# A change to a kernel

A Trainium2 kernel in raw Bass. Each change is traced through the code before it is run; then its result is given, and at the end why.

## The inputs

The reference program's inputs, by name, type and shape:

~~~text
x: float32 [4, 256, 128]
ctx_1024: float32 [4, 512, 128]
L0_attn_Wq: float32 [128, 128]
L0_attn_bq: float32 [128]
L0_attn_Wk: float32 [128, 128]
L0_attn_bk: float32 [128]
L0_attn_Wv: float32 [128, 128]
L0_attn_bv: float32 [128]
L0_attn_Wo: float32 [128, 128]
L0_attn_bo: float32 [128]
L0_xattn_Wq: float32 [128, 128]
L0_xattn_bq: float32 [128]
L0_xattn_Wk: float32 [128, 128]
L0_xattn_bk: float32 [128]
L0_xattn_Wv: float32 [128, 128]
L0_xattn_bv: float32 [128]
L0_ffn_Wr: float32 [8, 128]
L0_ffn_br: float32 [8]
L0_ffn_W1: float32 [8, 512, 128]
L0_ffn_b1: float32 [8, 512]
L0_ffn_W2: float32 [8, 128, 512]
L0_ffn_b2: float32 [8, 128]
~~~

## The kernel

This version passes the check below. Parts that the changes do not touch are left out, as marked.

~~~python
from contextlib import ExitStack
import concourse.bass as bass
from concourse import mybir
F32 = mybir.dt.float32
BF16 = mybir.dt.bfloat16
I32 = mybir.dt.int32
U32 = mybir.dt.uint32
ALU = mybir.AluOpType
ACT = mybir.ActivationFunctionType
AX = mybir.AxisListType
P = 128
B, S, D = 4, 256, 128
NT = S // P
TILES = B * NT
H = 16
DK = D // H
SK = 512
KT = SK // P
# ... lines 19 to 25 stand in the diff
REGION = B * S + P
ROWS = E * REGION + P
LATE = S // P + 1
XW = D + 4
NOBODY = 1 << 20
FT = (B * S - E) // P + E
FT_OFTEN = FT - 2
EBITS, EWORD = 3, 8
RBITS, RWORD = 7, 3
FTE = -(-FT // EWORD) * EWORD
FTR = -(-FT // RWORD) * RWORD
FTP = max(FTE, FTR)
assert E <= 1 << EBITS and ROWS // P <= 1 << RBITS
# ... lines 39 to 58 stand in the diff
         ("warm", -1, 6), ("norm2", -1, 0), ("x2t", -1, 0), ("warm", -1, 2), ("route", -1, 0),
         ("rank", -1, 0), ("warm", -1, 18)]
def schedule():
    out = list(START)
    for r in range(B):
        out += [(kind, r + rel, u) for kind, rel, u in ROUND if 0 <= r + rel < B and (r > 0 or rel >= 0)]
    return out + [(kind, B + rel, u) for kind, rel, u in CHAIN]
def expert_schedule(first, past):
    out = [("gather", first, 0)]
# ... lines 68 to 74 stand in the diff
    at = {"s": 0, "m": 0}
    out = {}
    for piece in order:
        for j, ring in enumerate(USES.get(piece[0], "")):
            out[(*piece, j)] = (at[ring] % 2, at[ring] // 2)
            at[ring] += 1
    return out
def decoder_kernel(nc, xtok, xT, ctxT, wts, cols, rows, w1T, w2T, b1c, b2r, tables, out):
    order = schedule()
    spans = [(0, FT_OFTEN), (FT_OFTEN, FT)]
    place = slots(order + expert_schedule(*spans[0]) + expert_schedule(*spans[1]))
    norm_at = {p: n + 1 for n, p in enumerate(q for q in order if q[0] in ("out", "cross"))}
    norms = len(norm_at)
# ... lines 88 to 94 stand in the diff
            return ctx.enter_context(nc.sbuf_tensor(name, shape, dt))
        def psum(name, cols_):
            return ctx.enter_context(nc.psum_tensor(name, [P, cols_], F32))
        def sem(name):
            return ctx.enter_context(nc.semaphore(name))
        w_sb = sb("w_sb", [P, 7 * D + E])
        cols_sb = sb("cols_sb", [P, 5])
        rows_sb = sb("rows_sb", [P, 2 * D + E])
        xT_sb = sb("xT_sb", [P, B * S])
        x_sb = sb("x_sb", [P, TILES, D])
        ctxT_sb = sb("ctxT_sb", [P, B * SK])
        w2_sb = sb("w2_sb", [P, E, FC, D])
        b1_sb = sb("b1_sb", [P, E * FC])
        b2_sb = sb("b2_sb", [P, E, D])
        tab_sb = sb("tab_sb", [P, NTAB])
        def W(i):
            return w_sb[:, i * D:(i + 1) * D] if i < WR else w_sb[:, WR * D:WR * D + E]
        def R(i):
            return rows_sb[:, i * D:(i + 1) * D] if i < BR else rows_sb[:, BR * D:BR * D + E]
        ident = sb("ident", [P, P])
        identb = sb("identb", [P, P], BF16)
        maskb = sb("maskb", [P, 4, P], BF16)
        before = sb("before", [P, P], BF16)
# ... lines 118 to 124 stand in the diff
        fills = tab_sb[0:1, S + 2 * E:S + 3 * E]
        lower = tab_sb[0:1, S + 3 * E:S + 3 * E + E * E].rearrange("p (a b) -> p a b", a=E)
# ... lines 127 to 137 stand in the diff
        es = sb("es", [P, EBUF, 1024])
        osb = sb("osb", [P, 4, S])
        rden = sb("rden", [P, NT, H])
        attn = sb("attn", [P, NT, D])
        attnT = sb("attnT", [P, S])
# ... lines 143 to 147 left out
        x1 = sb("x1", [P, TILES, D])
        x1T = sb("x1T", [P, S])
        q2T = sb("q2T", [P, S])
        k2T = sb("k2T", [P, KBUF, SK])
        v2 = sb("v2", [P, KBUF, KT, D])
        sc2 = sb("sc2", [P, KT, S])
        x2 = sb("x2", [P, TILES, XW])
# ... lines 155 to 158 left out
        hotb = sb("hotb", [P, TILES, E], BF16)
        slotf = sb("slotf", [P, NT])
        regionb = sb("regionb", [1, E], BF16)
        slot32 = sb("slot32", [P, TILES], I32)
# ... lines 163 to 176 left out
        room = es[:, :, :].rearrange("p k n -> p (k n)")
# ... lines 178 to 186 left out
        token_room = qx[:, :, :, :].rearrange("p b h t -> p (b h t)").bitcast(F32)
# ... lines 188 to 197 left out
        s_full = [sem(f"s_full{i}") for i in range(2)]
        s_free = [sem(f"s_free{i}") for i in range(2)]
        m_full = [sem(f"m_full{i}") for i in range(2)]
        m_free = [sem(f"m_free{i}") for i in range(2)]
# ... lines 202 to 225 stand in the diff
        pv_done = sem("pv_done")
        osb_ready = sem("osb_ready")
        turned = sem("turned")
        attn_ready = sem("attn_ready")
# ... lines 230 to 237 left out
        ld_b2 = sem("ld_b2")
        ld_tab = sem("ld_tab")
# ... lines 240 to 246 left out
        block = ctx.enter_context(nc.Block())
        def filled(eng, name, piece, j=0):
            slot, n = place[(*piece, j)]
            eng.wait_ge(ring[name][1][slot], n + 1)
            return ring[name][0][slot], ring[name][2][slot]
        def taken(eng, name, piece, j=0):
            slot, n = place[(*piece, j)]
            eng.wait_ge(ring[name][2][slot], n + 1)
        def vacant(pe, name, piece, j=0):
            slot, n = place[(*piece, j)]
            if n:
                pe.wait_ge(ring[name][2][slot], n)
            return ring[name][0][slot], ring[name][1][slot]
# ... lines 260 to 262 left out
                    for i in range(per_word)]
        def tile_experts(eng):
            return [e for k in range(FTE // EWORD) for e in word_values(eng, eword32, k, EBITS, EWORD, E - 1)]
        def tile_count(eng):
# ... lines 267 to 300 stand in the diff
                    sp.dma_start(w2_sb[:, e, :, :].rearrange("p c d -> p (c d)"), w2T[:, e * FC * D:(e + 1) * FC * D])\
                        .then_inc(ld_ffn, 16)
                if kind == "rank" and b == B - 2:
                    sp.wait_ge(ends_ready, 1)
                    for e in range(E):
                        row = sp.value_load(end32[0:1, e:e + 1], min_val=0, max_val=(E - 1) * REGION + (B - 1) * S)
                        sp.dma_start(sorted_dram[bass.ds(row, LATE * P), :].rearrange("(n p) w -> p n w", p=P),
                                     blank[:, :].unsqueeze(1).to_broadcast([P, LATE, XW])).then_inc(blanked, 16)
                if kind == "shift":
# ... lines 310 to 323 stand in the diff
                if i == len(experts):
                    experts.extend(word_values(sp, eword32, i // EWORD, EBITS, EWORD, E - 1))
                if i >= WBUF:
                    filled(sp, "s", ("up", i - WBUF, 0))
                sp.dma_start(w1_t[i % WBUF].rearrange("p (a f) -> p a f", a=1),
                             w1T.rearrange("p (e f) -> p e f", e=E)[:, bass.ds(experts[i], 1), :])\
                             .then_inc(w1_full[i % WBUF], 16)
            def load_tokens(i):
                if i == len(blocks):
                    blocks.extend(word_values(sp, rword32, i // RWORD, RBITS, RWORD, E * REGION // P))
                if i == 0:
                    sp.wait_ge(placed, 16 * TILES)
                sp.dma_start(xt[i], sorted_dram[bass.ds(blocks[i] * P, P), :]).then_inc(xt_full[i], 16)
            for i in range(2):
                load_w1(i)
            sp.wait_ge(table_ready, 2)
# ... lines 340 to 342 left out
                    load_w1(i + 2)
            with sp.If(tile_count(sp) > FT_OFTEN):
                for i in range(FT_OFTEN, FT):
                    load_w1(i)
# ... lines 347 to 353 stand in the diff
                ins.then_inc(signal, 1)
                pool.wait_ge(signal, signals[signal.name])
            own(pool.memset(ident[:, :], 0.0))
            own(pool.memset(maskb[:, :, :], 0.0))
            own(pool.affine_select(out=ident[:, :], in_=ident[:, :], compare_op=ALU.not_equal, fill=1.0, base=0,
                                   pattern=[[-1, P]], channel_multiplier=1))
# ... lines 360 to 387 stand in the diff
                    own(pool.tensor_tensor(rstd[:, k, :], var[:, k, :], mhalf[:, 0:NT], ALU.pow), rstd_ready)
                if kind == "rank":
                    if b == B - 1:
                        pool.wait_ge(blanked, 16 * (E + 1))
# ... lines 392 to 395 left out
            def write_tile(i):
                pool.wait_ge(yo_ready, i + 1)
                pool.indirect_dma_start(out=out, out_offset=bass.IndirectOffsetOnAxis(
                    ap=xt[i][:, D:D + 1].bitcast(I32), axis=0), in_=yo[i], in_offset=None,
                    bounds_check=B * S - 1, oob_is_err=False).then_inc(done, 16)
# ... lines 401 to 404 left out
            pool.wait_ge(table_ready, 1)
            count = tile_count(pool)
            write_tiles(*spans[0])
            with pool.If(count > FT_OFTEN):
# ... lines 409 to 434 stand in the diff
                    act.activation(vx[:, b % KBUF, :, :, 0:DK].rearrange("p t h d -> p (t h) d"),
                                   vp[:, 0:NT * D].rearrange("p (t h d) -> p (t h) d", t=NT, h=H), ACT.Copy)\
                                   .then_inc(free, 1)
                if kind == "ctx":
                    k2, free = filled(act, "m", piece, 0)
                    if b >= KBUF:
                        filled(act, "s", ("relu", b - KBUF, 0))
                    act.activation(k2T[:, b % KBUF, :], k2[:, :], ACT.Identity, bias=cols_sb[:, XBK:XBK + 1])\
                        .then_inc(free, 1)
                if kind == "shift":
                    mt, _f = filled(act, "m", piece)
                    if b >= 2:
                        act.wait_ge(shifted[b - 2][u], 32)
                    act.activation(mshift[:, b % 2, u, 0, :], mt[0:H, 0:P], ACT.Copy, scale=-1.0).then_inc(mhi_ready, 1)
                if kind == "exp":
                    sc, free = filled(act, "s", piece)
                    k = NU * b + u
# ... lines 452 to 458 stand in the diff
                        act.wait_ge(turned, b)
                    act.activation(osb[:, 0:2, :], ps_o[:, 0:512].rearrange("p (g q) -> p g q", g=2), ACT.Copy)
                    act.activation(osb[:, 2:4, :], ps_o[:, 512:1024].rearrange("p (g q) -> p g q", g=2),
                                   ACT.Copy).then_inc(osb_ready, 1)
                if kind == "back":
                    at, free = filled(act, "m", piece)
                    act.activation(attnT[:, :], at[:, 0:S], ACT.Identity, bias=cols_sb[:, BV:BV + 1]).then_inc(free, 1)
                if kind == "x1t":
                    at, free = filled(act, "m", piece)
                    act.activation(x1T[:, :], at[:, 0:S], ACT.Copy).then_inc(free, 1)
                if kind == "q2":
                    at, free = filled(act, "m", piece)
                    act.activation(q2T[:, :], at[:, 0:S], ACT.Identity, bias=cols_sb[:, XBQ:XBQ + 1]).then_inc(free, 1)
                if kind == "relu":
                    at, free = filled(act, "s", piece)
                    act.activation(sc2[:, :, :], at[:, :].rearrange("p (k q) -> p k q", k=KT), ACT.Relu)\
                        .then_inc(free, 1)
                if kind == "x2t":
                    at, free = filled(act, "m", piece)
                    act.activation(x2T[:, :], at[:, 0:S], ACT.Copy).then_inc(free, 1)
# ... lines 479 to 486 left out
            def tiles(first, past):
                for piece in expert_schedule(first, past):
# ... lines 489 to 491 left out
                    if kind == "gather":
                        at, free = filled(act, "m", piece)
                        if i >= 2:
                            filled(act, "s", ("up", i - 2, 0))
                        act.activation(xsT[i % 2], at[:, 0:P], ACT.Copy).then_inc(free, 1)
                    if kind == "up":
                        at, free = filled(act, "s", piece)
                        if i >= 2:
                            filled(act, "m", ("down", i - 2, 0))
                        for c in range(FC):
                            ins = act.activation(hT[i % 2][:, c * P:(c + 1) * P], at[:, c * P:(c + 1) * P], ACT.Relu,
                                                 bias=b1_sb[:, bass.ds(experts[i] * FC + c, 1)])
                        ins.then_inc(free, 1)
                for i in range(past - 3, past):
                    if i >= first:
                        deviation(i)
            tiles(*spans[0])
            with act.If(count > FT_OFTEN):
# ... lines 510 to 516 stand in the diff
            for piece in order:
# ... lines 518 to 529 stand in the diff
                if kind == "ctx":
                    pe.wait_ge(ld_ctx[2 * b // B], 16)
                    pe.wait_ge(ld_w, 16)
                    cT = ctxT_sb[:, b * SK:(b + 1) * SK]
                    k2, full = vacant(pe, "m", piece, 0)
                    pe.matmul(k2[:, :], W(XK), cT, start=True, stop=True).then_inc(full, 1)
                    v, full = vacant(pe, "m", piece, 1)
# ... lines 537 to 548 stand in the diff
                    hs = 512 // keys
                    for bank in range(2):
                        o = sc[:, bank * 512:(bank + 1) * 512].rearrange("p (h k) -> p h k", h=hs)
                        pe.matmul(o[:, :, t * P:keys], identb[:, :], maskb[:, 0:hs, :], start=True, stop=False,
# ... lines 553 to 559 stand in the diff
                    pe.wait_ge(attn_ready, B)
                    keep_warm(u)
                if kind == "shift":
                    for last in (NU // 2 * (u + 1) - 2, NU // 2 * (u + 1) - 1):
                        taken(pe, "s", ("max", b, last))
                    mt, full = vacant(pe, "m", piece)
                    pe.transpose(mt[0:H, 0:P], mx[:, b % 2, u * H // 2:(u + 1) * H // 2, :].rearrange("p h t -> p (h t)"),
                                 ident[:, :]).then_inc(full, 1)
# ... lines 568 to 585 stand in the diff
                        for j in range(4):
                            h = 4 * u + j
                            k, at = where(kt, h)
                            qs = S - kt * P
                            mm = pe.matmul(ps_o[VW * j:VW * (j + 1), u * S + kt * P:(u + 1) * S], vx[:, b % KBUF, kt, h, :],
                                           es[:, (NU * b + k) % EBUF, at:at + qs], start=(kt == 0), stop=(kt == 1))
                    mm.then_inc(pv_done, 1)
                if kind == "turn":
                    pe.wait_ge(osb_ready, b + 1)
                    for t in range(NT):
                        for g in range(4):
                            mm = pe.transpose(ps_o[:, t * 512 + g * P:t * 512 + (g + 1) * P],
                                              osb[:, g, t * P:(t + 1) * P], ident[:, :])
                    mm.then_inc(turned, 1)
                if kind == "back":
                    pe.wait_ge(attn_ready, b + 1)
                    at, full = vacant(pe, "m", piece)
                    for t in range(NT):
                        mm = pe.transpose(at[:, t * P:(t + 1) * P], attn[:, t, :], ident[:, :])
                    mm.then_inc(full, 1)
                if kind == "out":
                    taken(pe, "m", ("back", b, 0))
                    y, full = vacant(pe, "m", piece)
                    for t in range(NT):
                        mm = pe.matmul(y[:, t * D:(t + 1) * D], attnT[:, t * P:(t + 1) * P], W(WO), start=True, stop=True)
                    mm.then_inc(full, 1)
                if kind == "x1t":
                    pe.wait_ge(x1_ready, b + 1)
                    at, full = vacant(pe, "m", piece)
                    for t in range(NT):
                        mm = pe.transpose(at[:, t * P:(t + 1) * P], x1[:, b * NT + t, :], ident[:, :])
                    mm.then_inc(full, 1)
                if kind == "q2":
                    taken(pe, "m", ("x1t", b, 0))
                    at, full = vacant(pe, "m", piece)
                    pe.matmul(at[:, 0:S], W(XQ), x1T[:, :], start=True, stop=True).then_inc(full, 1)
                if kind == "relu":
                    taken(pe, "m", ("q2", b, 0))
                    taken(pe, "m", ("ctx", b, 0))
                    at, full = vacant(pe, "s", piece)
# ... lines 626 to 628 left out
                    mm.then_inc(full, 1)
                if kind == "cross":
# ... lines 631 to 637 left out
                    mm.then_inc(full, 1)
                if kind == "x2t":
# ... lines 640 to 643 left out
                    mm.then_inc(full, 1)
                if kind == "route":
# ... lines 646 to 650 left out
                    mm.then_inc(full, 1)
                if kind == "rank":
                    pe.wait_ge(hot_ready, b + 1)
                    if b == 0:
                        pe.wait_ge(consts, 2)
# ... lines 656 to 664 left out
                    mm.then_inc(full, 1)
# ... lines 666 to 670 left out
            def tiles(first, past):
                for piece in expert_schedule(first, past):
                    kind, i, _u = piece
                    if kind == "gather":
                        pe.wait_ge(xt_full[i], 16)
                        at, full = vacant(pe, "m", piece)
                        pe.transpose(at[:, 0:P], xt[i][:, 0:D], ident[:, :]).then_inc(full, 1)
                    if kind == "up":
                        pe.wait_ge(w1_full[i % WBUF], 16 * (i // WBUF + 1))
                        taken(pe, "m", ("gather", i, 0))
                        at, full = vacant(pe, "s", piece)
                        for c in range(FC):
                            mm = pe.matmul(at[:, c * P:(c + 1) * P], w1_t[i % WBUF][:, c * P:(c + 1) * P], xsT[i % 2],
                                           start=True, stop=True)
                        mm.then_inc(full, 1)
                    if kind == "down":
                        taken(pe, "s", ("up", i, 0))
                        at, full = vacant(pe, "m", piece)
                        w2 = w2_sb[:, bass.ds(experts[i], 1), :, :].rearrange("p a c d -> p (a c) d")
                        for c in range(FC):
                            mm = pe.matmul(at[:, 0:D], hT[i % 2][:, c * P:(c + 1) * P], w2[:, c, :],
                                           start=(c == 0), stop=(c == FC - 1))
                        mm.then_inc(full, 1)
# ... lines 694 to 697 left out
        def _(v):
            link = [0]
            def mark(ins):
                link[0] += 1
                ins.then_inc(dve, 1)
                return link[0]
            def own(ins):
                v.wait_ge(dve, mark(ins))
            def variance(k):
                for t in range(NT):
                    ins = v.bn_stats(stats[:, t, :], z[k][:, t, :])
                own(ins)
                for t in range(NT):
                    ins = v.bn_aggr(mv[:, k, t, :], stats[:, t, :])
                own(ins)
                v.tensor_scalar(var[:, k, :], mv[:, k, :, 1], EPS, None, ALU.add).then_inc(var_ready, 1)
            def normalise(k, dst, ready):
                for t in range(NT):
# ... lines 716 to 740 stand in the diff
                    if b >= KBUF:
                        filled(v, "m", ("cross", b - KBUF, 0))
                    v.tensor_tensor(v2[:, b % KBUF, :, :], vp[:, :].rearrange("p (k d) -> p k d", k=KT),
                                    R(XBV).unsqueeze(1).to_broadcast([P, KT, D]), ALU.add).then_inc(free, 1)
                if kind == "max":
                    sc, free = filled(v, "s", piece)
                    t, h0, n = max_unit(u)
                    if u == 0 and b >= 2:
                        filled(v, "m", ("shift", b - 2, 1))
                    v.tensor_reduce(mx[:, b % 2, h0:h0 + n, t], sc[:, :].rearrange("p (h k) -> p h k", h=n), AX.X,
                                    ALU.max).then_inc(free, 1)
                if kind == "shift":
                    mt, free = filled(v, "m", piece)
                    v.wait_ge(mhi_ready, 2 * b + u + 1)
                    v.scalar_tensor_tensor(out=mshift[:, b % 2, u, 1, :], in0=mt[0:H, 0:P], scalar=-1.0,
# ... lines 756 to 762 stand in the diff
                    e = es[:, (NU * b + u) % EBUF, :].rearrange("p (h q) -> p h q", h=nh)
                    v.scalar_tensor_tensor(out=e, in0=e, scalar=CEIL, in1=decay[:, 0:qs].unsqueeze(1).to_broadcast([P, nh, qs]),
                                           op0=ALU.min, op1=ALU.mult).then_inc(p_ready, 1)
                if kind == "turn":
                    v.wait_ge(turned, b + 1)
                    o = ps_o[:, :].rearrange("p (t h w) -> p t h w", t=NT, h=H)
                    if b:
                        filled(v, "m", ("back", b - 1, 0))
                    for t in range(NT):
                        ins = v.reciprocal(rden[:, t, :], o[:, t, :, DK])
                    own(ins)
                    for t in range(NT):
                        ins = v.tensor_tensor(attn[:, t, :].rearrange("p (h d) -> p h d", h=H), o[:, t, :, 0:DK],
                                              rden[:, t, :].unsqueeze(2).to_broadcast([P, H, DK]), ALU.mult)
                        if t == 0:
                            own(ins)
                    ins.then_inc(attn_ready, 1)
                if kind == "out":
                    y, free = filled(v, "m", piece)
                    v.wait_ge(residual_ready, 1)
                    if b:
                        v.wait_ge(x1_ready, b)
                    ins = v.tensor_tensor(z[0][:, :, :], y[:, 0:NT * D].rearrange("p (t d) -> p t d", t=NT),
                                          x_sb[:, b * NT:(b + 1) * NT, :], ALU.add)
                    ins.then_inc(free, 1)
                    taken(v, "m", piece)
# ... lines 789 to 792 left out
                if kind == "cross":
                    y, free = filled(v, "m", piece)
# ... lines 795 to 797 left out
                    ins = v.tensor_tensor(z[1][:, :, :], y[:, 0:NT * D].rearrange("p (t d) -> p t d", t=NT),
                                          x1[:, b * NT:(b + 1) * NT, :], ALU.add)
                    ins.then_inc(free, 1)
# ... lines 801 to 805 left out
                if kind == "route":
# ... lines 807 to 809 left out
                    v.tensor_tensor(lg[:, :, :], at[:, 0:NT * E].rearrange("p (t e) -> p t e", t=NT),
                                    R(BR).unsqueeze(1).to_broadcast([P, NT, E]), ALU.add).then_inc(free, 1)
# ... lines 812 to 821 left out
                if kind == "rank":
# ... lines 823 to 830 left out
                    v.tensor_copy(total[:, :], at[0:1, NT * E:(NT + 1) * E]).then_inc(free, 1)
# ... lines 832 to 854 left out
            v.wait_ge(ld_b2, 16)
# ... lines 856 to 866 left out
            def tiles(first, past):
                own(residual(first))
                for piece in expert_schedule(first, past):
                    kind, i, _u = piece
                    if kind == "down":
                        at, free = filled(v, "m", piece)
                        k = i % ZBUF
                        v.tensor_tensor(zt[k], at[:, 0:D], xres[i % 2], ALU.add).then_inc(free, 1)
# ... lines 875 to 877 left out
                        v.tensor_scalar(vart[:, k:k + 1], mvt[:, k, 1:2], EPS, None, ALU.add).then_inc(vart_ready, 1)
# ... lines 879 to 888 left out
NTAB = S + 3 * E + E * E + FTP * E + 2 * FTP
# ... lines 890 to 898 left out
    half, k = divmod(u, NU // 2)
# ... lines 900 to 904 left out
def kernel(**inputs):
# ... lines 906 to 925 left out
    for name, v in arrays.items():
        arrays[name] = np.ascontiguousarray(v)
        args.append(nc.dram_tensor(name, v.shape, mybir.dt.from_np(v.dtype), kind="ExternalInput").ap())
    args.append(nc.dram_tensor("out", (B * S, D), F32, kind="ExternalOutput").ap())
# ... lines 930 to 932 left out
~~~

## The check

Each version is built for the chip and then run in the instruction-level simulator with its race detector on. The run must end, and the outputs must be finite and agree with the reference within bounds. A version can fail by a data race, a semaphore race, a deadlock, NaN or inf, wrong values, a read of memory that it has not written, or a refusal by the build. The simulator fills memory that was never written with NaN and refuses most reads of bytes that still belong to an earlier tile.

## Change 1, to the kernel above

~~~diff
--- before.py
+++ after.py
@@ -19,7 +19,7 @@
 E, FF = 8, 512
 FC = FF // P
 PARTS = 3
-MROW = 96
+PAIRS = PARTS * PARTS * DK
 VW = 32
 EPS = 1e-5
 DECAY = 0.25
@@ -39,20 +39,21 @@
 WBUF = 6
 ZBUF = 4
 ONES2 = 0x3F803F80
+TCOLS = S + 2 * E
 SHUT = -1e30
 CEIL = 1e30
 UNITS = [(0, 0, 4), (0, 4, 4), (1, 0, 8), (0, 8, 4), (0, 12, 4), (1, 8, 8)]
 NU = len(UNITS)
 KBUF = 3
 EBUF = 7
-START = [("proj", 0, 0), ("proj", 1, 0), ("ctx", 0, 0), ("ctx", 1, 0), ("max", 0, 0), ("max", 0, 1),
-         ("max", 0, 2), ("max", 0, 3), ("max", 0, 4), ("max", 0, 5), ("shift", 0, 0), ("shift", 0, 1)]
+START = [("proj", 0, 0), ("proj", 1, 0), ("rouse", 0, 8), ("max", 0, 0), ("max", 0, 1), ("max", 0, 2),
+         ("max", 0, 3), ("shift", 0, 0), ("max", 0, 4), ("max", 0, 5), ("shift", 0, 1)]
 ROUND = [("pv", -1, 2), ("max", 1, 0), ("pv", -1, 3), ("evac", -1, 0), ("max", 1, 1), ("x2t", -2, 0),
          ("max", 1, 2), ("turn", -1, 0), ("exp", 0, 0), ("exp", 0, 1), ("back", -1, 0), ("out", -1, 0),
          ("exp", 0, 2), ("norm1", -1, 0), ("proj", 2, 0), ("route", -2, 0), ("exp", 0, 3), ("exp", 0, 4),
          ("x1t", -1, 0), ("exp", 0, 5), ("max", 1, 3), ("q2", -1, 0), ("pv", 0, 0), ("relu", -1, 0),
          ("pv", 0, 1), ("rank", -2, 0), ("shift", 1, 0), ("max", 1, 4), ("max", 1, 5), ("cross", -1, 0),
-         ("ctx", 2, 0), ("shift", 1, 1), ("norm2", -1, 0)]
+         ("ctx", 0, 0), ("shift", 1, 1), ("norm2", -1, 0)]
 CHAIN = [("pv", -1, 2), ("pv", -1, 3), ("evac", -1, 0), ("turn", -1, 0), ("back", -1, 0), ("out", -1, 0),
          ("x2t", -2, 0), ("warm", -1, 8), ("norm1", -1, 0), ("route", -2, 0), ("x1t", -1, 0),
          ("warm", -1, 2), ("q2", -1, 0), ("rank", -2, 0), ("warm", -1, 1), ("relu", -1, 0), ("cross", -1, 0),
@@ -68,7 +69,7 @@
     for i in range(first, past + 1):
         out += [("gather", i + 1, 0), ("up", i, 0), ("down", i - 1, 0)]
     return [p for p in out if first <= p[1] < past]
-USES = {"proj": "mm", "ctx": "mm", "max": "s", "shift": "m", "exp": "s", "back": "m", "out": "m",
+USES = {"proj": "mmm", "ctx": "mm", "max": "s", "shift": "m", "exp": "s", "back": "m", "out": "m",
         "x1t": "m", "q2": "m", "relu": "s", "cross": "m", "x2t": "m", "route": "m", "rank": "m",
         "gather": "m", "up": "s", "down": "m"}
 def slots(order):
@@ -88,7 +89,7 @@
     WQ, WK, WV, WO, XQ, XK, XV, WR = range(8)
     BQ, BK, XBQ, XBK, BV = range(5)
     BO, XBV, BR = range(3)
-    parts_dram = nc.dram_tensor("parts_dram", [B, 1 + PARTS, D, PARTS * S], BF16, kind="Internal").ap()
+    parts_dram = nc.dram_tensor("parts_dram", [B, 2, PARTS, DK, H, S], BF16, kind="Internal").ap()
     sorted_dram = nc.dram_tensor("sorted_dram", [ROWS, XW], F32, kind="Internal").ap()
     with ExitStack() as ctx:
         def sb(name, shape, dt=F32):
@@ -118,7 +119,7 @@
         onesb = sb("onesb", [P, P], BF16)
         blank = sb("blank", [P, XW])
         mhalf = sb("mhalf", [P, NT])
-        bq_scaled = sb("bq_scaled", [P, 1])
+        ones = sb("ones", [2, S], BF16)
         decay = tab_sb[:, 0:S]
         rank8 = tab_sb[:, S:S + E]
         region = tab_sb[:, S + E:S + 2 * E]
@@ -127,11 +128,10 @@
         number = tab_sb[0:1, S + 3 * E + E * E:S + 3 * E + E * E + FTP * E].rearrange("p (i e) -> p i e", e=E)
         eplace = tab_sb[0:1, NTAB - 2 * FTP:NTAB - FTP]
         rplace = tab_sb[0:1, NTAB - FTP:NTAB]
-        qk32 = sb("qk32", [P, 2, 2, S])
-        rest = sb("rest", [P, 2, 2, S])
-        parts = sb("parts", [P, 2, 2 * PARTS - 1, 2, S], BF16)
-        qx = sb("qx", [P, KBUF, H, S], BF16)
-        kx = sb("kx", [P, KBUF, H, S], BF16)
+        rest = sb("rest", [P, 2, S])
+        parts = sb("parts", [P, 2, 2, PARTS, S], BF16)
+        qx = sb("qx", [P, B, H, S], BF16)
+        kx = sb("kx", [P, B, H, S], BF16)
         vx = sb("vx", [P, KBUF, NT, H, VW])
         mx = sb("mx", [P, 2, H, NT])
         mshift = sb("mshift", [H, 2, 2, 2, P], BF16)
@@ -202,24 +202,27 @@
         ring = {"s": (ps_s, s_full, s_free), "m": (ps_m, m_full, m_free)}
         ld_w = sem("ld_w")
         ld_rows = sem("ld_rows")
+        ld_qk = sem("ld_qk")
         ld_x0 = sem("ld_x0")
+        ld_cols = sem("ld_cols")
+        ld_wv = sem("ld_wv")
         ld_xT = sem("ld_xT")
         ld_x = sem("ld_x")
         ld_ctx = [sem(f"ld_ctx{i}") for i in range(2)]
         ld_ffn = sem("ld_ffn")
-        stored = [[sem(f"stored{b}_{k}") for k in range(1 + PARTS)] for b in range(B)]
-        spread = [sem(f"spread{b}") for b in range(B)]
+        stored = [[sem(f"stored{b}_{w}") for w in range(2)] for b in range(B)]
+        spread = [[sem(f"spread{b}_{half}") for half in range(2 if b == 0 else 1)] for b in range(B)]
         shifted = [[sem(f"shifted{b}_{u}") for u in range(2)] for b in range(B)]
         pool_done = sem("pool_done")
         consts = sem("consts")
-        zeroed = sem("zeroed")
+        ones_ready = sem("ones_ready")
+        ones_rows = sem("ones_rows")
         residual_ready = sem("residual_ready")
         dve = sem("dve")
         var_ready = sem("var_ready")
         rstd_ready = sem("rstd_ready")
         vx_ready = sem("vx_ready")
         first_part = sem("first_part")
-        bq_ready = sem("bq_ready")
         parts_ready = sem("parts_ready")
         mhi_ready = sem("mhi_ready")
         p_ready = sem("p_ready")
@@ -267,34 +270,52 @@
             return eng.value_load(ntiles32[0:1, 0:1], min_val=0, max_val=FT)
         @block.sync
         def _(sp):
-            sp.dma_start(w_sb[:, 0:3 * D], wts[:, 0:3 * D]).then_inc(ld_x0, 16)
-            sp.dma_start(xT_sb[:, 0:S], xT[:, 0:S]).then_inc(ld_x0, 16)
-            sp.dma_start(cols_sb[:, :], cols).then_inc(ld_x0, 16)
-            sp.dma_start(xT_sb[:, S:], xT[:, S:]).then_inc(ld_xT, 16)
-            sp.dma_start(w_sb[:, 3 * D:], wts[:, 3 * D:]).then_inc(ld_w, 16)
-            half = B * SK // 2
-            sp.dma_start(ctxT_sb[:, 0:half], ctxT[:, 0:half]).then_inc(ld_ctx[0], 16)
+            sp.dma_start(w_sb[:, 0:2 * D], wts[:, 0:2 * D]).then_inc(ld_qk, 16)
+            sp.dma_start(w_sb[:, 2 * D:3 * D], wts[:, 2 * D:3 * D]).then_inc(ld_wv, 16)
+            sp.dma_start(xT_sb[:, S:2 * S], xT[:, S:2 * S]).then_inc(ld_xT, 16)
+            sp.wait_ge(ones_ready, 1)
+            sp.dma_start(kx[PAIRS:PAIRS + 2, :, :, :].rearrange("o b h t -> o (b h) t"),
+                         ones[:, :].unsqueeze(1).to_broadcast([2, B * H, S])).then_inc(ones_rows, 16)
+            span = B * SK // 2
             for piece in order:
                 kind, b, u = piece
                 if kind == "proj":
-                    for k in range(1 + PARTS):
-                        sp.wait_ge(parts_ready, 3 * b + min(k + 1, 3))
-                        src = parts[:, b % 2, 0:PARTS, 0, :] if k == 0 else parts[:, b % 2, k - 1:k - 1 + PARTS, 1, :]
-                        sp.dma_start(parts_dram[b, k].rearrange("p (i t) -> p i t", i=PARTS), src)\
-                            .then_inc(stored[b][k], 16)
-                    sp.wait_ge(zeroed, min(2 * b + 2, B + KBUF))
-                    if b >= KBUF:
-                        filled(sp, "s", ("exp", b - KBUF, NU - 1))
-                    for x, k, c in [(qx, 0, c) for c in range(PARTS)] + [(kx, 1 + c, c) for c in range(PARTS)]:
-                        sp.wait_ge(stored[b][k], 16)
-                        sp.dma_start(x[c * PARTS * DK:(c + 1) * PARTS * DK, b % KBUF, :, :], parts_dram[b, k].rearrange(
-                            "(h d) (i t) -> (d i) h t", d=DK, i=PARTS)).then_inc(spread[b], 16)
+                    def store(w, i):
+                        sp.dma_start(parts_dram[b, w, i].rearrange("d h t -> h d t"), parts[:, b % 2, w, i, :])\
+                            .then_inc(stored[b][w], 16)
+                    for w in range(2):
+                        sp.wait_ge(first_part, 2 * b + w + 1)
+                        store(w, 0)
+                    for w in range(2):
+                        for i in range(1, PARTS):
+                            sp.wait_ge(parts_ready, 4 * b + 2 * w + i)
+                            store(w, i)
+                    for part in range(2 if b == 0 else 1):
+                        n = H // 2 if b == 0 else H
+                        heads = slice(part * n, (part + 1) * n)
+                        q_rows, k_rows = [parts_dram[b, w, :, :, heads, :].rearrange("i d h t -> i d (h t)") for w in range(2)]
+                        sp.wait_ge(stored[b][0], 16 * PARTS)
+                        for c in range(PARTS):
+                            sp.dma_start(qx[c * PARTS * DK:(c + 1) * PARTS * DK, b, heads, :],
+                                         q_rows[c].unsqueeze(0).to_broadcast([PARTS, DK, n * S])).then_inc(spread[b][part], 16)
+                        sp.wait_ge(stored[b][1], 16 * PARTS)
+                        sp.dma_start(kx[0:PAIRS, b, heads, :], k_rows.rearrange("i d n -> (i d) n").unsqueeze(0)
+                                     .to_broadcast([PARTS, PARTS * DK, n * S])).then_inc(spread[b][part], 16)
                     if b == 0:
-                        sp.dma_start(tab_sb[:, :], tables).then_inc(ld_tab, 16)
+                        sp.dma_start(tab_sb[:, 0:TCOLS], tables[:, 0:TCOLS]).then_inc(ld_tab, 16)
+                        sp.dma_start(tab_sb[0:1, TCOLS:], tables[0:1, TCOLS:]).then_inc(ld_tab, 16)
+                        sp.dma_start(xT_sb[:, 2 * S:], xT[:, 2 * S:]).then_inc(ld_xT, 16)
+                    if b == 1:
+                        sp.dma_start(w_sb[:, 3 * D:], wts[:, 3 * D:]).then_inc(ld_w, 16)
+                        sp.dma_start(ctxT_sb[:, 0:span], ctxT[:, 0:span]).then_inc(ld_ctx[0], 16)
+                        sp.dma_start(x_sb[:, :, :], xtok.rearrange("(n p) d -> p n d", p=P)).then_inc(ld_x, 16)
                     if b == 2:
                         sp.dma_start(b1_sb[:, :], b1c).then_inc(ld_ffn, 16)
                         sp.wait_ge(blank_ready, 1)
                         sp.dma_start(sorted_dram[E * REGION:, :], blank[:, :]).then_inc(blanked, 16)
+                        sp.dma_start(ctxT_sb[:, span:], ctxT[:, span:]).then_inc(ld_ctx[1], 16)
+                        sp.dma_start(b2_sb[:, :, :].rearrange("p e d -> p (e d)"), b2r.partition_broadcast(P))\
+                            .then_inc(ld_b2, 16)
                 if kind == "max" and 0 <= NU * (b - 1) + u < E:
                     e = NU * (b - 1) + u
                     filled(sp, "s", piece)
@@ -310,14 +331,8 @@
                     taken(sp, "m", piece)
                     heads = slice(u * H // 2, (u + 1) * H // 2)
                     for i in range(2):
-                        sp.dma_start(qx[MROW + i:MROW + i + 1, b % KBUF, heads, :].rearrange("o h (t q) -> o (h t) q", t=NT),
+                        sp.dma_start(qx[PAIRS + i:PAIRS + i + 1, b, heads, :].rearrange("o h (t q) -> o (h t) q", t=NT),
                                      mshift[:, b % 2, u, i, :]).then_inc(shifted[b][u], 16)
-                    if b == 0 and u == 0:
-                        sp.dma_start(x_sb[:, :, :], xtok.rearrange("(n p) d -> p n d", p=P)).then_inc(ld_x, 16)
-                    if b == 0 and u == 1:
-                        sp.dma_start(ctxT_sb[:, half:], ctxT[:, half:]).then_inc(ld_ctx[1], 16)
-                        sp.dma_start(b2_sb[:, :, :].rearrange("p e d -> p (e d)"), b2r.partition_broadcast(P))\
-                            .then_inc(ld_b2, 16)
             sp.wait_ge(table_ready, 1)
             experts, blocks = [], []
             def load_w1(i):
@@ -347,7 +362,7 @@
                     load_tokens(i)
         @block.gpsimd
         def _(pool):
-            pool.dma_start(rows_sb[:, :], rows.partition_broadcast(P)).then_inc(ld_rows, 16)
+            pool.dma_start(cols_sb[:, :], cols).then_inc(ld_cols, 16)
             signals = {}
             def own(ins, signal=pool_done):
                 signals[signal.name] = signals.get(signal.name, 0) + 1
@@ -360,28 +375,22 @@
             own(pool.affine_select(out=maskb[:, :, :], in_=maskb[:, :, :], compare_op=ALU.is_ge, fill=SHUT, base=0,
                                    pattern=[[0, 4], [-1, P]], channel_multiplier=1))
             own(pool.tensor_copy(identb[:, :], ident[:, :]), consts)
-            for b in range(KBUF):
-                own(pool.memset(qx[64:P, b, :, :].bitcast(U32), 0), zeroed)
-                own(pool.memset(kx[64:P, b, :, :].bitcast(U32), 0))
-                own(pool.memset(kx[MROW:MROW + 2, b, :, :].bitcast(U32), ONES2), zeroed)
-            pool.wait_ge(ld_x, 16)
-            pool.wait_ge(ld_rows, 16)
-            own(pool.tensor_tensor(x_sb[:, :, :], x_sb[:, :, :],
-                                   R(BO).unsqueeze(1).to_broadcast([P, TILES, D]), ALU.add), residual_ready)
+            pool.dma_start(rows_sb[:, :], rows.partition_broadcast(P)).then_inc(ld_rows, 16)
             own(pool.memset(blank[:, :], 0.0))
             own(pool.memset(blank[:, D:D + 1].bitcast(I32), NOBODY), blank_ready)
             own(pool.memset(mhalf[:, :], -0.5))
             own(pool.memset(x2[:, :, D:XW], 0.0))
             own(pool.iota(x2[:, :, D].bitcast(I32), pattern=[[P, TILES]], base=0, channel_multiplier=1))
             own(pool.memset(onesb[:, :], 1.0))
-            pool.wait_ge(ld_tab, 16)
-            own(pool.tensor_copy(regionb[:, :], region[0:1, :]))
             own(pool.affine_select(out=before[:, :], in_=onesb[:, :], compare_op=ALU.is_gt, fill=0.0, base=0,
-                                   pattern=[[1, P]], channel_multiplier=-1), consts)
+                                   pattern=[[1, P]], channel_multiplier=-1))
+            pool.wait_ge(ld_tab, 32)
+            own(pool.tensor_copy(regionb[:, :], region[0:1, :]), consts)
+            pool.wait_ge(ld_x, 16)
+            pool.wait_ge(ld_rows, 16)
+            own(pool.tensor_tensor(x_sb[:, :, :], x_sb[:, :, :],
+                                   R(BO).unsqueeze(1).to_broadcast([P, TILES, D]), ALU.add), residual_ready)
             for kind, b, u in order:
-                if kind == "exp" and u == NU - 1 and b + KBUF < B:
-                    filled(pool, "s", (kind, b, u))
-                    own(pool.memset(qx[MROW:MROW + 2, b % KBUF, :, :].bitcast(U32), 0), zeroed)
                 if kind in ("out", "cross"):
                     pool.wait_ge(var_ready, norm_at[(kind, b, u)])
                     k = 0 if kind == "out" else 1
@@ -409,26 +418,19 @@
                 write_tiles(*spans[1])
         @block.scalar
         def _(act):
-            act.wait_ge(ld_x0, 48)
-            act.activation(bq_scaled[:, :], cols_sb[:, BQ:BQ + 1], ACT.Copy, scale=float(DK) ** -0.5)\
-                .then_inc(bq_ready, 1)
-            act.wait_ge(bq_ready, 1)
+            act.dma_start(xT_sb[:, 0:S], xT[:, 0:S]).then_inc(ld_x0, 16)
+            act.wait_ge(ld_cols, 16)
             for piece in order:
                 kind, b, u = piece
                 if kind == "proj":
-                    qk, free = filled(act, "m", piece, 0)
                     if b >= 2:
-                        act.wait_ge(parts_ready, 3 * (b - 1))
-                    act.activation(qk32[:, b % 2, 0, :], qk[:, 0:S], ACT.Identity, bias=bq_scaled[:, :],
-                                   scale=float(DK) ** -0.5)
-                    act.activation(qk32[:, b % 2, 1, :], qk[:, S:2 * S], ACT.Identity,
-                                   bias=cols_sb[:, BK:BK + 1]).then_inc(free, 1)
-                    taken(act, "m", piece, 0)
-                    if b >= 2:
-                        for k in range(1 + PARTS):
-                            act.wait_ge(stored[b - 2][k], 16)
-                    act.activation(parts[:, b % 2, 0, :, :], qk32[:, b % 2, :, :], ACT.Copy).then_inc(first_part, 1)
-                    vp, free = filled(act, "m", piece, 1)
+                        for w in range(2):
+                            act.wait_ge(stored[b - 2][w], 16 * PARTS)
+                    for w in range(2):
+                        y, _f = filled(act, "m", piece, w)
+                        act.activation(parts[:, b % 2, w, 0, :], y[:, 0:S], ACT.Identity,
+                                       bias=cols_sb[:, BQ + w:BQ + w + 1]).then_inc(first_part, 1)
+                    vp, free = filled(act, "m", piece, 2)
                     act.wait_ge(vx_ready, 1)
                     if b >= KBUF:
                         act.wait_ge(pv_done, 4 * (b - KBUF + 1))
@@ -452,7 +454,7 @@
                     if k >= EBUF:
                         ob, ou = divmod(k - EBUF, NU)
                         act.wait_ge(pv_done, 4 * ob + (2 if ou < 3 else 4))
-                    act.activation(es[:, k % EBUF, :], sc[:, :], ACT.Exp).then_inc(free, 1)
+                    act.activation(es[:, k % EBUF, :], sc[:, :], ACT.Exp, scale=float(DK) ** -0.5).then_inc(free, 1)
                 if kind == "evac":
                     act.wait_ge(pv_done, 4 * b + 4)
                     if b:
@@ -510,7 +512,8 @@
                 tiles(*spans[1])
         @block.tensor
         def _(pe):
-            pe.wait_ge(ld_x0, 48)
+            pe.wait_ge(ld_x0, 16)
+            pe.wait_ge(ld_qk, 16)
             def keep_warm(times):
                 for _i in range(times):
                     pe.matmul(ps_o[:, 0:512], identb[:, :], maskb[:, :, :], start=True, stop=True)
@@ -518,12 +521,14 @@
                 kind, b, u = piece
                 if kind == "proj":
                     if b:
-                        pe.wait_ge(ld_xT, 16)
+                        pe.wait_ge(ld_xT, 16 if b == 1 else 32)
                     xTb = xT_sb[:, b * S:(b + 1) * S]
-                    qk, full = vacant(pe, "m", piece, 0)
-                    pe.matmul(qk[:, 0:S], W(WQ), xTb, start=True, stop=True)
-                    pe.matmul(qk[:, S:2 * S], W(WK), xTb, start=True, stop=True).then_inc(full, 1)
-                    v, full = vacant(pe, "m", piece, 1)
+                    for w in (WQ, WK):
+                        y, full = vacant(pe, "m", piece, w)
+                        pe.matmul(y[:, 0:S], W(w), xTb, start=True, stop=True).then_inc(full, 1)
+                    if b == 0:
+                        pe.wait_ge(ld_wv, 16)
+                    v, full = vacant(pe, "m", piece, 2)
                     for t in range(NT):
                         mm = pe.matmul(v[:, t * D:(t + 1) * D], xTb[:, t * P:(t + 1) * P], W(WV), start=True, stop=True)
                     mm.then_inc(full, 1)
@@ -537,12 +542,12 @@
                     for t in range(KT):
                         mm = pe.matmul(v[:, t * D:(t + 1) * D], cT[:, t * P:(t + 1) * P], W(XV), start=True, stop=True)
                     mm.then_inc(full, 1)
+                if kind == "rouse":
+                    pe.wait_ge(consts, 1)
+                    keep_warm(u)
                 if kind == "max":
-                    if u == 0:
-                        pe.wait_ge(spread[b], 16 * 2 * PARTS)
-                        pe.wait_ge(zeroed, min(2 * b + 2, B + KBUF))
-                        if b == 0:
-                            pe.wait_ge(consts, 1)
+                    if u == 0 or b == 0 and u == NU // 2:
+                        pe.wait_ge(spread[b][u // (NU // 2) if b == 0 else 0], 16 * (PARTS + 1))
                     sc, full = vacant(pe, "s", piece)
                     t, h0, _n = max_unit(u)
                     keys = (t + 1) * P
@@ -553,7 +558,7 @@
                                   skip_group_check=True)
                         for j in range(hs):
                             h = h0 + bank * hs + j
-                            mm = pe.matmul(o[:, j, :], qx[:, b % KBUF, h, t * P:(t + 1) * P], kx[:, b % KBUF, h, 0:keys],
+                            mm = pe.matmul(o[:, j, :], qx[0:PAIRS, b, h, t * P:(t + 1) * P], kx[0:PAIRS, b, h, 0:keys],
                                            start=False, stop=(j == hs - 1), skip_group_check=True)
                     mm.then_inc(full, 1)
                 if kind == "warm":
@@ -568,18 +573,20 @@
                 if kind == "exp":
                     if u % (NU // 2) == 0:
                         pe.wait_ge(shifted[b][u // (NU // 2)], 32)
+                        if b == 0 and u == 0:
+                            pe.wait_ge(ones_rows, 16)
                     sc, full = vacant(pe, "s", piece)
                     kt, h0, n = UNITS[u]
                     qs = S - kt * P
                     for j in range(n):
                         h = h0 + j
-                        mm = pe.matmul(sc[:, j * qs:(j + 1) * qs], kx[:, b % KBUF, h, kt * P:(kt + 1) * P],
-                                       qx[:, b % KBUF, h, kt * P:S], start=True, stop=True)
+                        mm = pe.matmul(sc[:, j * qs:(j + 1) * qs], kx[0:PAIRS + 2, b, h, kt * P:(kt + 1) * P],
+                                       qx[0:PAIRS + 2, b, h, kt * P:S], start=True, stop=True)
                     mm.then_inc(full, 1)
                 if kind == "pv":
                     pe.wait_ge(p_ready, NU * b + (3 if u < 2 else 6))
                     if u == 0:
-                        taken(pe, "m", ("proj", b, 0), 1)
+                        taken(pe, "m", ("proj", b, 0), 2)
                         if b:
                             pe.wait_ge(attn_ready, b)
                     for kt in range(NT):
@@ -716,25 +723,28 @@
                     ins = v.tensor_scalar(dst[:, t, :], z[k][:, t, :], mv[:, k, t, 0:1], rstd[:, k, t:t + 1],
                                           ALU.subtract, ALU.mult)
                 ins.then_inc(ready, 1)
+            v.memset(ones[:, :].bitcast(U32), ONES2).then_inc(ones_ready, 1)
             v.memset(vx[:, :, :, :, :].rearrange("p b t h w -> p (b t h) w")[:, :, DK + 1:VW], 0.0)
             v.memset(vx[:, :, :, :, :].rearrange("p b t h w -> p (b t h) w")[:, :, DK:DK + 1], 1.0)\
                 .then_inc(vx_ready, 1)
             for piece in order:
                 kind, b, u = piece
                 if kind == "proj":
-                    v.wait_ge(first_part, b + 1)
-                    qk, r = qk32[:, b % 2, :, :], rest[:, b % 2, :, :]
-                    p = [parts[:, b % 2, i, :, :] for i in range(PARTS)]
-                    rests = [mark(v.tensor_tensor(r[:, w, :], qk[:, w, :], p[0][:, w, :], ALU.subtract)) for w in range(2)]
-                    seconds = []
+                    if b == 0:
+                        v.wait_ge(ld_cols, 16)
+                    if b >= 2:
+                        for w in range(2):
+                            v.wait_ge(stored[b - 2][w], 16 * PARTS)
                     for w in range(2):
-                        v.wait_ge(dve, rests[w])
-                        seconds.append(mark(v.tensor_copy(p[1][:, w, :], r[:, w, :])))
-                    for w in range(2):
-                        v.wait_ge(dve, seconds[w])
-                        v.tensor_tensor(p[2][:, w, :], r[:, w, :], p[1][:, w, :], ALU.subtract).then_inc(parts_ready, 1)
-                    v.tensor_copy(parts[:, b % 2, PARTS:2 * PARTS - 1, 1, :], parts[:, b % 2, 0:PARTS - 1, 1, :])\
-                        .then_inc(parts_ready, 1)
+                        p = [parts[:, b % 2, w, i, :] for i in range(PARTS)]
+                        y, free = filled(v, "m", piece, w)
+                        v.wait_ge(first_part, 2 * b + w + 1)
+                        v.scalar_tensor_tensor(out=rest[:, w, :], in0=y[:, 0:S], scalar=cols_sb[:, BQ + w:BQ + w + 1],
+                                               in1=p[0], op0=ALU.add, op1=ALU.subtract).then_inc(free, 1)
+                        taken(v, "m", piece, w)
+                        v.tensor_copy(p[1], rest[:, w, :]).then_inc(parts_ready, 1)
+                        v.wait_ge(parts_ready, 4 * b + 2 * w + 1)
+                        v.tensor_tensor(p[2], rest[:, w, :], p[1], ALU.subtract).then_inc(parts_ready, 1)
                 if kind == "ctx":
                     vp, free = filled(v, "m", piece, 1)
                     v.wait_ge(ld_rows, 16)
@@ -756,7 +766,7 @@
                                            in1=mshift[:, b % 2, u, 0, :], op0=ALU.mult, op1=ALU.subtract)\
                                            .then_inc(free, 1)
                 if kind == "exp":
-                    v.wait_ge(ld_tab, 16)
+                    v.wait_ge(ld_tab, 32)
                     taken(v, "s", piece)
                     kt, h0, nh = UNITS[u]
                     qs = S - kt * P
~~~

### Trace

1. Hunks in order.
 - Constants: `MROW` becomes `PAIRS` = 3*3*8 = 72. `TCOLS` = 272 is new.
 - `START`/`ROUND`: "rouse" is added, the first shift moves before max 4, and ctx moves to `("ctx", 0, 0)`.
 - `USES["proj"]` is `"mmm"`, and `parts_dram` has a new shape.
 - Buffers: `ones` is new; `qk32` and `bq_scaled` go; `rest` and `parts` shrink; `qx`/`kx` hold B=4 batches.
 - Semaphores: `ld_qk`, `ld_cols`, `ld_wv`, `ones_ready`, `ones_rows` are new; `stored`/`spread` are regrouped; `zeroed` and `bq_ready` go.
 - SP: loads, stores and spreads are rewritten.
 - Pool: the zero fills go, and the waits are reordered.
 - ACT: projection evacuation, and the Exp scale.
 - PE: load waits, three projection slots, rouse, and matmuls over 72/74 rows.
 - DVE: the memset of `ones`, and a new split into parts.

2. PSUM ring "m". proj 0 takes slots 0,1,0 and proj 1 takes 1,0,1. PE's V projection of b=0 waits `m_free[0]>=1`, which comes from DVE's `scalar_tensor_tensor(...).then_inc(free, 1)` for w=0. That instruction waits `first_part>=1`, which comes from ACT, and ACT needs only the first matmul. proj 1 w=0 needs `m_free[1]>=1` from DVE w=1. proj 1 w=1 needs `m_free[0]>=2` from ACT's vx copy, which needs `vx_ready`, and that is ahead of DVE's loop. No cycle. Can ACT and DVE read one bank at once? DVE waits `2 * b + w + 1` on `first_part`, so ACT's read has ended. Only DVE frees the bank, after both reads.

3. DVE split. `rest[:, w, :]` is written, `taken(v, "m", piece, w)` waits its completion, then p[1] is copied, and `parts_ready>=4*b+2*w+1` precedes the subtraction. For b=0 the counts are 1,2,3,4, and for b=3 they are 13..16. Is `rest` overwritten too early in b=1? Its w=0 read is count 2, and the wait for 3 precedes. Its w=1 read is count 4, and the wait for 5 precedes the next w=1 write. The instruction has one PSUM input, one bf16 SBUF input and one [P,1] scalar, all from partition 0, which is legal. `cols_sb` is covered by `ld_cols` on both ACT and DVE.

4. Reuse of `parts`. At b=2 ACT and DVE both wait `stored[0][w]>=48`. Three stores feed each such semaphore and only the total is awaited. The i=2 store itself waited `parts_ready` 4*b+2*w+2, so DVE's reads are over as well. Closed.

5. DMA layouts. Store: the source partition is p=8h+d, and the destination `"d h t -> h d t"` walks h, d, t: 16*8*256 elements against 128*256, in the same order. The q spread fills rows 24c..24c+23 with part c three times. The k spread fills 72 rows with parts 0,1,2 three times. Row 24c+8i+d therefore pairs q part c with k part i, which gives all nine products. The dimension lists differ ([24,n,S] against [3,8,n*S]) while the counts match. The shift DMA also pairs [1,16,128] with [16,128], so ranks need not agree; whether every such regrouping is accepted is not shown. The SBUF sides step partitions in dim 0 only, as the Trainium skill's DMA page requires.

6. Spread counts. Each group has 3 q DMAs and one k DMA, 64 in all, and PE waits `16 * (PARTS + 1)` = 64. For b=0 it waits group 0 at u=0 and group 1 at u=3. Units 0-2 use heads 0-7 and units 3-5 heads 8-15. Closed.

7. Rows 72 and 73 without the zero fills. max reads `qx[0:PAIRS]` and `kx[0:PAIRS]`, all spread. exp reads 74 rows: qx 72-73 come from the shift DMAs under `shifted[b][half]>=32`, and kx 72-73 from the `ones` DMA under `ones_rows>=16`. `ones` is memset before that DMA by `sp.wait_ge(ones_ready, 1)`. No unwritten row is read. Shift 0 needs max 1 and 2, both ahead of it in `START`.

8. Scaling. The raw scores' maximum is subtracted inside the matmul and `scale=float(DK) ** -0.5` multiplies the difference. The bias is no longer pre-scaled, which agrees. Values stay equivalent.

9. Table and constants. `tab_sb` columns from 272 are read only as `tab_sb[0:1, ...]` in the printed views, so the one-row load covers them. The two loads total 32, and the printed waits ask for 32. `consts` reaches 2 after `before` and `regionb`. rouse waits `consts>=1`, which covers `ident`, `maskb` and `identb`, and it writes `ps_o` before any reader.

10. Moved loads. ctx 0 stands in round 0 after proj 2, while `ld_w` and `ld_ctx[0]` are issued at SP's proj 1 and `ld_ctx[1]` at proj 2. relu b is in round b+1, after ctx b. Pool sets `blank_ready` before its `ld_x` wait, so SP's proj 2 cannot lock with it. pv now takes index 2, the V slot.

11. Space. qx and kx grow by 16384 B per partition in all. `qk32` (4096), half of `rest` (2048) and part of `parts` (4096) go, and `ones` adds 512, so the net is about +6.6 KB. The printed buffers come to about 197 KB of about 212,800 B, with small ones unseen. A refusal looks unlikely.

12. `ld_xT`. SP issues `xT_sb[:, S:2 * S]` with `.then_inc(ld_xT, 16)` at the start, and at the end of proj 0 `xT_sb[:, 2 * S:]` with another 16 on the same semaphore. PE waits `16 if b == 1 else 32`. Can the second DMA add to the semaphore while PE still needs the first? SP reaches the second issue after `ones_ready`, `first_part` 1 and 2, `parts_ready` 1..4 and both `stored[0]` totals. None of these depends on the first xT DMA or on PE's proj 1: proj 0 uses `xT_sb[:, 0:S]` under `ld_x0`. SP never waits on `ld_xT`.

13. Does sharing the SP queue order the two? The Trainium skill's DMA page says that completion is not FIFO per issuing engine, that a DMA's 16 increments come from engines finishing independently, and that with two DMAs in flight on one semaphore a wait for the first's 16 can pass before the first has landed. The value 16 can thus be a mix of both transfers. PE would then read `xT_sb[:, 256:512]` early. In time the first DMA has a long lead, but no semaphore makes that an order. `ld_tab`, `stored` and `spread` wait only for totals, so they lack this shape.

14. Weighing. Dataflow, slots, initialised rows and values close. The one open fault is `pe.wait_ge(ld_xT, 16 if b == 1 else 32)`, which increments of two unordered DMAs can meet. The forecast is a semaphore race report. The doubt is whether the detector treats DMAs of one queue as ordered.

Verdict before the run: it fails with a semaphore race (chance of passing: 27 in 100).

### Result

The version passed the check.

## Why change 1 passed

A near version failed with a data race:

~~~text
PsumBankConflict: PSUM bank conflict (core 0): DVE READ(ps_m0) and the earlier Activation READ(ps_m0) both use PSUM bank 4, partitions 0-31, and nothing orders them: the earlier instruction is Activation instruction #3 and engine DVE is only synchronized with Activation instructions through #2.
Prior Instruction I-845 : ACT Activation out=[dt.bfloat16@parts_set+768:[[3072, 128], [1, 256]]] in=[dt.float32@ps_m0_set+256:[[512, 128], [1, 256]], dt.float32@cols_sb_set+1:[[5, 128], [1, 1]], 1, 0] func=ActivationFunctionType.Identity  update:S[first_part]++1
[cut]
~~~

From that version to this one (the hunks that bear on the fault; one other is left out):

~~~diff
--- before.py
+++ after.py
@@ -70,5 +70,5 @@
         out += [("gather", i + 1, 0), ("up", i, 0), ("down", i - 1, 0)]
     return [p for p in out if first <= p[1] < past]
-USES = {"proj": "mm", "ctx": "mm", "max": "s", "shift": "m", "exp": "s", "back": "m", "out": "m",
+USES = {"proj": "mmm", "ctx": "mm", "max": "s", "shift": "m", "exp": "s", "back": "m", "out": "m",
         "x1t": "m", "q2": "m", "relu": "s", "cross": "m", "x2t": "m", "route": "m", "rank": "m",
         "gather": "m", "up": "s", "down": "m"}
@@ -427,9 +427,9 @@
                         for w in range(2):
                             act.wait_ge(stored[b - 2][w], 16 * PARTS)
-                    qk, _f = filled(act, "m", piece, 0)
                     for w in range(2):
-                        act.activation(parts[:, b % 2, w, 0, :], qk[:, w * S:(w + 1) * S], ACT.Identity,
+                        y, _f = filled(act, "m", piece, w)
+                        act.activation(parts[:, b % 2, w, 0, :], y[:, 0:S], ACT.Identity,
                                        bias=cols_sb[:, BQ + w:BQ + w + 1]).then_inc(first_part, 1)
-                    vp, free = filled(act, "m", piece, 1)
+                    vp, free = filled(act, "m", piece, 2)
                     act.wait_ge(vx_ready, 1)
                     if b >= KBUF:
@@ -524,10 +524,10 @@
                         pe.wait_ge(ld_xT, 16 if b == 1 else 32)
                     xTb = xT_sb[:, b * S:(b + 1) * S]
-                    qk, full = vacant(pe, "m", piece, 0)
-                    pe.matmul(qk[:, 0:S], W(WQ), xTb, start=True, stop=True)
-                    pe.matmul(qk[:, S:2 * S], W(WK), xTb, start=True, stop=True).then_inc(full, 1)
+                    for w in (WQ, WK):
+                        y, full = vacant(pe, "m", piece, w)
+                        pe.matmul(y[:, 0:S], W(w), xTb, start=True, stop=True).then_inc(full, 1)
                     if b == 0:
                         pe.wait_ge(ld_wv, 16)
-                    v, full = vacant(pe, "m", piece, 1)
+                    v, full = vacant(pe, "m", piece, 2)
                     for t in range(NT):
                         mm = pe.matmul(v[:, t * D:(t + 1) * D], xTb[:, t * P:(t + 1) * P], W(WV), start=True, stop=True)
@@ -731,5 +731,4 @@
                 kind, b, u = piece
                 if kind == "proj":
-                    qk, free = ring["m"][0][place[(*piece, 0)][0]], ring["m"][2][place[(*piece, 0)][0]]
                     if b == 0:
                         v.wait_ge(ld_cols, 16)
@@ -739,12 +738,9 @@
                     for w in range(2):
                         p = [parts[:, b % 2, w, i, :] for i in range(PARTS)]
+                        y, free = filled(v, "m", piece, w)
                         v.wait_ge(first_part, 2 * b + w + 1)
-                        ins = v.scalar_tensor_tensor(out=rest[:, w, :], in0=qk[:, w * S:(w + 1) * S], scalar=cols_sb[:, BQ + w:BQ + w + 1],
-                                                     in1=p[0], op0=ALU.add, op1=ALU.subtract)
-                        if w == 0:
-                            own(ins)
-                        else:
-                            ins.then_inc(free, 1)
-                            taken(v, "m", piece)
+                        v.scalar_tensor_tensor(out=rest[:, w, :], in0=y[:, 0:S], scalar=cols_sb[:, BQ + w:BQ + w + 1],
+                                               in1=p[0], op0=ALU.add, op1=ALU.subtract).then_inc(free, 1)
+                        taken(v, "m", piece, w)
                         v.tensor_copy(p[1], rest[:, w, :]).then_inc(parts_ready, 1)
                         v.wait_ge(parts_ready, 4 * b + 2 * w + 1)
~~~

The riskiest place is the projection evacuation, where ACT and DVE both read the same product. In the near version Q and K shared one slot: ACT looped over `qk[:, w * S:(w + 1) * S]` in `ps_m0`, and DVE started its w=0 read as soon as `first_part` reached 1. Nothing then ordered ACT's w=1 read.

The message fits. The earlier ACT instruction reads `ps_m0_set+256` with `cols_sb_set+1` and writes `parts_set+768`, which is w=1 of batch 0. The DVE side is not printed; it is likely the w=0 `scalar_tensor_tensor`.

The rule comes from the message and agrees with the Trainium skill's PSUM page: ACT and DVE must not touch one bank and quadrant together, two reads at different columns included.

Here `"proj": "mmm"` gives Q, K and V of batch 0 slots 0, 1, 0. `y, free = filled(v, "m", piece, w)` with `v.wait_ge(first_part, 2 * b + w + 1)` lets DVE read a bank only after ACT's only Q or K read of it. ACT's next read is in the other slot. V reuses slot 0 only after DVE's `.then_inc(free, 1)`, through PE's `vacant`. The simulator passed this; a chip run was not run.

The trace in hindsight. Step 12 went wrong, and 13 and 14 rest on it. It said of SP's waits: "None of these depends on the first xT DMA". It assumed that only an explicit wait on `ld_xT` could order the two loads.

SP waits `stored[0][w]` at `16 * PARTS` before issuing the second. Those stores follow the first xT load on the SP queue, and their outer dims (128 source partitions, 16 heads at the destination) likely give k=16. The Trainium skill's DMA page says each engine's increment lands only after every earlier write from that engine. A full count from all 16 engines therefore covers the first load, its increments included. The passage about a later k=1 DMA, on which step 13 leaned, is a different case. Whether the detector reasons this way is not shown; the passing version has these lines and drew no report.

Step 2 closed the real risk but left out half the reason: the `first_part` wait protects only because w=1 sits in the other bank. The near version had that same wait.

To carry over. When two engines read one PSUM product in pieces, check that the signal releasing the second reader covers every read the first still has in that bank. Before calling two DMAs on one semaphore unordered, look for a full-count wait between them on a later same-queue DMA that, like the first, uses all 16 engines.
